# A change to a kernel

A Trainium2 kernel in Tile for eight cores. Each change is traced through the code before it is run; then its result is given, and at the end why.

## The inputs

From the reference program:

~~~python
kernel_name = 'mk_adj_preln_d2_adj_r2_1636cf'
~~~

The reference program's inputs, by name, type and shape, before any split over the cores:

~~~text
x: bfloat16 [4096, 128]
adj: bfloat16 [4096, 4096]
L0_gnn_embed: bfloat16 [128, 128]
L0_gnn_layer: bfloat16 [256, 128]
L0_gnn_embed_bias: bfloat16 [128]
L0_gnn_layer_bias: bfloat16 [128]
L1_gnn_weight: bfloat16 [128, 128]
L1_gnn_bias: bfloat16 [128]
~~~

## The kernel

This version passes the check below.

~~~python
import contextlib
import ml_dtypes
import numpy as np
import concourse.bass as bass
from concourse import mybir
F32 = mybir.dt.float32
BF16 = mybir.dt.bfloat16
U16 = mybir.dt.uint16
I32 = mybir.dt.int32
U32 = mybir.dt.uint32
AF = mybir.ActivationFunctionType
OP = mybir.AluOpType
AX = mybir.AxisListType
GROUPS = [list(range(8))]
LN_EPS = 1e-5
EPS = 1e-7
MAX_TANH = float(np.float32(1.0 - 1e-6))
MAX_TANH2 = float(np.float32(np.float64(np.float32(1.0 - 1e-6)) ** 2))
STEP = 640.0
BIG = 262144.0
SIGN = 32768.0
TINY = 1e-30
NEG_MIN = float(np.finfo(np.float32).min)
def input_shard_spec():
    c8 = ("core_a", "core_b", "hbm")
    return {"x": (c8, None), "adj": (c8, None)}
def bq(ap, n=128):
    return ap.unsqueeze(2).to_broadcast([128, 4, n])
def bf2(ap):
    return ap.unsqueeze(1).to_broadcast([128, 2, 4])
def bf(ap):
    return ap.unsqueeze(1).to_broadcast([128, 4, ap.shape[-1]])
def kernel(tc, ins, outs):
    nc = tc.nc
    V, S, G, T = nc.vector, nc.scalar, nc.gpsimd, nc.tensor
    x, adj = ins["x"], ins["adj"]
    out = outs[0]
    bf16 = ml_dtypes.bfloat16
    ident_np = np.eye(128, dtype=np.float32)
    tri_np = np.triu(np.full((128, 128), STEP, np.float32), 1) + BIG * ident_np
    const_d = nc.inline_tensor(np.concatenate([ident_np, tri_np], axis=1).astype(bf16), name="const_mats")
    p = np.arange(128)
    digit_np = np.where(p[:, None] // 16 == np.arange(8)[None, :], (p % 16 + 1)[:, None], 0)
    before_np = (p[:, None] < p[None, :]).astype(np.float32)
    limit_np = np.tile(np.repeat([32, 128, 256, 384], 4), (128, 1))
    slot_np = (4 + p[:, None] // 32 == np.arange(8)[None, :]).astype(np.float32)
    const2_np = np.concatenate([digit_np, before_np, np.ones((128, 128)), limit_np, slot_np], axis=1)
    count_d = nc.inline_tensor(np.tile(np.arange(1, 385), (128, 1)).astype(np.uint16), name="const_count")
    const2_d = nc.inline_tensor(const2_np.astype(np.float32).astype(bf16), name="const_rank")
    tab = nc.dram_tensor("pool_table", [4097, 128], BF16)
    with contextlib.ExitStack() as st:
        pool = st.enter_context(tc.sbuf_pool(name="sb", bufs=1))
        rot = st.enter_context(tc.sbuf_pool(name="rot", bufs=3))
        mkp = st.enter_context(tc.sbuf_pool(name="mkp", bufs=8))
        ps = st.enter_context(tc.psum_pool(name="ps", bufs=1))
        def sb(name, shape, dt=F32):
            return pool.tile(shape, dt, name=name)
        xs = sb("xs", [128, 4, 128], BF16)
        nc.sync.dma_start(out=xs[:], in_=x[:, :].rearrange("(p q) f -> p q f", q=4))
        cm = sb("cm", [128, 256], BF16)
        nc.scalar.dma_start(out=cm[:], in_=const_d[:, :])
        ident, tri = cm[:, 0:128], cm[:, 128:256]
        we = sb("we", [128, 128], BF16)
        nc.scalar.dma_start(out=we[:], in_=ins["L0_gnn_embed"][:, :])
        b1 = sb("b1", [128, 128], BF16)
        G.dma_start(out=b1[:], in_=ins["L0_gnn_embed_bias"][:].partition_broadcast(128))
        an = [pool.tile([128, 4, 512], BF16, tag=f"an{c}", name=f"an{c}") for c in range(8)]
        adjr = adj[:, :].rearrange("(p q) j -> p q j", q=4)
        for c in range(8):
            nc.sync.dma_start(out=an[c][:], in_=adjr[:, :, c * 512 : (c + 1) * 512])
        wl = sb("wl", [128, 2, 128], BF16)
        G.dma_start(out=wl[:], in_=ins["L0_gnn_layer"][:, :].rearrange("(c k) f -> k c f", c=2))
        b2 = sb("b2", [128, 128], BF16)
        G.dma_start(out=b2[:], in_=ins["L0_gnn_layer_bias"][:].partition_broadcast(128))
        b3 = sb("b3", [128, 1], BF16)
        wg = sb("wg", [128, 128], BF16)
        cm2 = sb("cm2", [128, 288], BF16)
        digit, before, ones2 = cm2[:, 0:8], cm2[:, 8:136], cm2[:, 136:264]
        limit, slot = cm2[:, 264:280], cm2[:, 280:288]
        count = sb("count", [128, 384], U16)
        ones = sb("ones", [128, 1], BF16)
        V.memset(ones[:], 1.0)
        hot = sb("hot", [128, 1])
        V.memset(hot[:], 0.5)
        ex = sb("ex", [128, 4])
        V.memset(ex[:], -0.5)
        nbig = sb("nbig", [128, 1])
        V.memset(nbig[:], -(BIG - SIGN))
        zrow = sb("zrow", [1, 128], BF16)
        V.memset(zrow[:], 0.0)
        accw = sb("accw", [128, 1024], BF16)
        accd = sb("accd", [128, 512], BF16)
        V.memset(accw[:], 0.0)
        V.memset(accd[:], 0.0)
        at = sb("at", [128, 32, 512], BF16)
        w16 = sb("w16", [128, 32, 512], U16)
        uid = [0]
        def sc(shape=(128, 4)):
            uid[0] += 1
            return pool.tile(list(shape), F32, name=f"sc{uid[0]}")
        def tt(in0, in1, op, shape=(128, 4)):
            o = sc(shape)
            V.tensor_tensor(out=o[:], in0=in0, in1=in1, op=op)
            return o
        def ts(in0, s1, op0, s2=None, op1=None):
            o = sc()
            if op1 is None:
                V.tensor_scalar(out=o[:], in0=in0, scalar1=s1, scalar2=None, op0=op0)
            else:
                V.tensor_scalar(out=o[:], in0=in0, scalar1=s1, scalar2=s2, op0=op0, op1=op1)
            return o
        def stt(in0, s, in1, op0, op1):
            o = sc()
            V.scalar_tensor_tensor(out=o[:], in0=in0, scalar=s, in1=in1, op0=op0, op1=op1)
            return o
        def rowstats(src, mv, q):
            st6 = sc((128, 6))
            V.bn_stats(out=st6[:], in_=src)
            V.bn_aggr(out=mv[:, q], in_=st6[:])
        def rowstats4(srcs, mv):
            st6 = sc((128, 4, 6))
            for q in range(4):
                V.bn_stats(out=st6[:, q], in_=srcs[q])
            for q in range(4):
                V.bn_aggr(out=mv[:, q], in_=st6[:, q])
        def gather(tags, name, srcs):
            dsts = [pool.tile([128, 8, 256], BF16, tag=tags[k], name=f"{name}_{k}") for k in range(2)]
            with tc.collective(replica_groups=GROUPS, shared_outs=[d[:] for d in dsts], sems=2) as cc:
                incs = [
                    cc.remote_dma_broadcast_einops(dsts[k][:], srcs[k][:].rearrange("p q f -> p (q f)"), remote_sem=cc.sems[k], repeat="R p f -> S p R f")
                    for k in range(2)
                ]
                for k in range(2):
                    cc.wait_inc(cc.sems[k], incs[k], acquire=[dsts[k][:]])
            return dsts
        half_tiles = [4 * r + q for half in range(2) for r in range(8) for q in (2 * half, 2 * half + 1)]
        def block(gs, t):
            r, q = divmod(t, 4)
            return gs[q // 2][:, r, (q % 2) * 128 : (q % 2 + 1) * 128]
        def bias_col(w, b, name):
            junk = pool.tile([128, 128], F32, tag="jk", name=name + "_j")
            col = sb(name + "_c", [128, 1])
            V.scalar_tensor_tensor(out=junk[:], in0=w, scalar=1.0, in1=b[:], op0=OP.mult, op1=OP.mult, accum_out=col[:])
            colb = sb(name + "_cb", [128, 1], BF16)
            V.tensor_copy(out=colb[:], in_=col[:])
            return colb
        def sumsq(b, name):
            junk = pool.tile([128, 128], F32, tag="jk", name=name + "_j")
            col = sb(name, [128, 1])
            V.scalar_tensor_tensor(out=junk[:], in0=b[:], scalar=1.0, in1=b[:], op0=OP.mult, op1=OP.mult, accum_out=col[:])
            colp = sb(name + "p", [128, 1])
            V.tensor_scalar(out=colp[:], in0=col[:], scalar1=1.0, scalar2=None, op0=OP.add)
            return col, colp
        def warm(func):
            junk = sc((128, 1))
            S.activation(junk[:], hot[:], func)
        tr_count = [0]
        def at_tr(n, _=None):
            r, u = divmod(n, 2)
            tag = "tp" if tr_count[0] % 5 in (0, 3) else "xr"
            tr_count[0] += 1
            tpa = ps.tile([128, 1024], BF16, tag=tag, bufs=2 if tag == "tp" else 3, name="tpa")
            for v in range(2):
                for q in range(4):
                    src = an[r][:, q].rearrange("p (k s) -> p s k", s=4)[:, 2 * u + v]
                    T.transpose(tpa[:, v * 512 + q * 128 : v * 512 + (q + 1) * 128], src, ident)
            return tpa
        def at_ev(n, tpa, eng):
            dst = at[:, 2 * n : 2 * n + 2].rearrange("p t i -> p (t i)")
            if eng == "a":
                S.copy(dst, tpa[:])
            else:
                V.tensor_copy(out=dst, in_=tpa[:])
        smc = ps.tile([128, 256], F32, tag="sm", bufs=1, name="smc")
        cnt = smc[:, 16:144].rearrange("p (q t) -> p q t", q=4)
        mks = {}
        def mask(r):
            mk = mkp.tile([128, 4, 512], BF16, name="mk")
            V.tensor_scalar(
                out=mk[:].rearrange("p t i -> p (t i)"),
                in0=at[:, 4 * r : 4 * r + 4].rearrange("p t i -> p (t i)"),
                scalar1=0.0, scalar2=None, op0=OP.not_equal,
            )
            mks[r] = mk
        xrs = {}
        def rank_mm(t):
            mk = mks[t // 4]
            xr = ps.tile([128, 512], F32, tag="xr", bufs=3, name="xr")
            T.matmul(xr[:], lhsT=tri, rhs=mk[:, t % 4], start=True, stop=True)
            for q in range(4):
                T.matmul(cnt[:, q, t : t + 1], lhsT=mk[:, t % 4, q * 128 : (q + 1) * 128], rhs=ones[:], start=True, stop=True)
            xrs[t] = xr
        def rank_ev(t, eng):
            xr = xrs.pop(t)
            if eng == "a":
                S.activation(w16[:, t], xr[:], AF.Relu, bias=nbig[:])
            else:
                V.tensor_scalar(out=w16[:, t], in0=xr[:], scalar1=BIG - SIGN, scalar2=0.0, op0=OP.subtract, op1=OP.max)
        m1 = {}
        def first_mask(r):
            m1[r] = pool.tile([128, 4, 512], BF16, tag=f"an{r}", name=f"m1_{r}")
            V.tensor_scalar(
                out=m1[r][:].rearrange("p t i -> p (t i)"),
                in0=w16[:, 4 * r : 4 * r + 4].rearrange("p t i -> p (t i)"),
                scalar1=SIGN, scalar2=None, op0=OP.is_equal,
            )
        cds_ps = []
        def codes(t):
            if not cds_ps:
                for k in range(2):
                    cds_ps.append(ps.tile([128, 2, 256], F32, tag="tp", bufs=2, name=f"cd{k}"))
            r, qj = divmod(t, 4)
            for q in range(4):
                dst = cds_ps[q // 2][:, q % 2].rearrange("p (r o s) -> p r o s", r=8, s=4)[:, r, :, qj]
                T.matmul(dst, lhsT=w16[:, t, q * 128 : (q + 1) * 128].bitcast(BF16), rhs=digit, start=True, stop=True)
        queue = list(range(32))
        order = []
        def fill_mm(k=1):
            for _ in range(k):
                if queue:
                    t = queue.pop(0)
                    rank_mm(t)
                    order.append(t)
        pending_codes = []
        def fill_ev(eng):
            if order:
                t = order.pop(0)
                rank_ev(t, eng)
                pending_codes.append(t)
        def fill_codes(keep=2):
            while len(pending_codes) > keep:
                codes(pending_codes.pop(0))
        PE, ACT, DVE = mybir.EngineType.PE, mybir.EngineType.Activation, mybir.EngineType.DVE
        with tc.manual_schedule(engines={PE, ACT, DVE, mybir.EngineType.Pool}):
            warm(AF.Ln)
            h = sb("h", [128, 4, 128], BF16)
            sqj = sb("sqj", [128, 4, 128])
            mv, s2u, gg, rs, rs2 = sc((128, 4, 2)), sc(), sc(), sc(), sc()
            rowstats4([xs[:, q] for q in range(4)], mv)
            for q in range(4):
                V.tensor_scalar(out=h[:, q], in0=xs[:, q], scalar1=mv[:, q, 0:1], scalar2=0.0, op0=OP.subtract, op1=OP.max)
                S.activation(sqj[:, q], h[:, q], AF.Square, accum_out=s2u[:, q : q + 1])
            vpe = ts(mv[:, :, 1], LN_EPS, OP.add)
            tp = ps.tile([128, 512], BF16, tag="acc", bufs=1, name="tp")
            for q in range(4):
                T.transpose(tp[:, q * 128 : (q + 1) * 128], h[:, q], ident)
            hT = pool.tile([128, 512], BF16, tag="hT", name="hT")
            V.tensor_copy(out=hT[:], in_=tp[:])
            V.reciprocal(rs2[:], vpe[:])
            junk = ps.tile([128, 512], F32, tag="acc", bufs=1, name="junk")
            def keep_warm(k):
                for _ in range(k):
                    T.matmul(junk[:, 0:256], lhsT=ident, rhs=cm[:, 0:256], start=True, stop=True)
            g = ps.tile([128, 4, 128], F32, tag="w", bufs=1, name="g")
            for q in range(4):
                T.matmul(g[:, q], lhsT=hT[:, q * 128 : (q + 1) * 128], rhs=we[:], start=True, stop=True)
            ta0 = at_tr(0)
            ta1 = at_tr(1)
            s2h = tt(s2u[:], rs2[:], OP.mult)
            lo = ts(s2h[:], EPS * EPS, OP.max)
            cl = ts(s2h[:], EPS * EPS, OP.max, MAX_TANH2, OP.min)
            rn, l1, l2 = sc(), sc(), sc()
            G.tensor_tensor(out=rn[:], in0=lo[:], in1=ex[:], op=OP.pow)
            G.tensor_tensor(out=rs[:], in0=vpe[:], in1=ex[:], op=OP.pow)
            for q in range(4):
                S.activation(sqj[:, q], g[:, q], AF.Square, accum_out=gg[:, q : q + 1])
            at_ev(0, ta0, "v")
            eb = bias_col(we[:], b1, "eb")
            y1, y1p = sumsq(b1, "y1")
            for q in range(4):
                T.matmul(smc[:, q : q + 1], lhsT=hT[:, q * 128 : (q + 1) * 128], rhs=eb[:], start=True, stop=True)
            ta2 = at_tr(2)
            keep_warm(3)
            S.activation(l2[:], cl[:], AF.Ln, bias=1.0, scale=-1.0)
            ggc = ts(gg[:], TINY, OP.max)
            rgg = sc()
            G.tensor_tensor(out=rgg[:], in0=ggc[:], in1=ex[:], op=OP.pow)
            n = stt(rn[:], 1.0 / MAX_TANH, cl[:], OP.max, OP.mult)
            S.activation(l1[:], n[:], AF.Ln, bias=1.0)
            warm(AF.Tanh)
            kr = tt(rn[:], rs[:], OP.mult)
            kg = tt(kr[:], ggc[:], OP.mult)
            gbs = sc()
            V.tensor_copy(out=gbs[:], in_=smc[:, 0:4])
            ta = stt(l2[:], -0.5, l1[:], OP.mult, OP.add)
            tk = tt(ta[:], kg[:], OP.mult)
            at_ev(1, ta1, "v")
            ta3 = at_tr(3)
            keep_warm(3)
            nv = tt(tk[:], rgg[:], OP.mult)
            th = sc()
            S.activation(th[:], nv[:], AF.Tanh)
            warm(AF.Ln)
            at_ev(2, ta2, "a")
            ta4 = at_tr(4)
            keep_warm(8)
            ta5 = at_tr(5)
            keep_warm(8)
            ta6 = at_tr(6)
            keep_warm(8)
            ta7 = at_tr(7)
            keep_warm(8)
            def mob(th, rgg, gb, y2, y2p):
                s = tt(th[:], rgg[:], OP.mult)
                x2 = tt(th[:], th[:], OP.mult)
                a0 = stt(s[:], 2.0, gb[:], OP.mult, OP.mult)
                den = stt(x2[:], y2[:], a0[:], OP.mult, OP.add)
                be = ts(x2[:], -1.0, OP.mult, 1.0, OP.add)
                dc = ts(den[:], 1.0, OP.add, EPS, OP.max)
                a1 = ts(a0[:], y2p[:], OP.add)
                rd = sc()
                V.reciprocal(rd[:], dc[:])
                al = tt(s[:], a1[:], OP.mult)
                return al, be, rd, den, a1, x2
            al, be, rd, den, a1, x2 = mob(th, rgg, gbs, y1, y1p)
            q1 = stt(x2[:], -1.0, a1[:], OP.add, OP.add)
            qd = stt(den[:], 1.0, q1[:], OP.add, OP.mult)
            r2 = tt(rd[:], rd[:], OP.mult)
            w2 = tt(qd[:], r2[:], OP.mult)
            low = ts(w2[:], EPS * EPS, OP.max)
            clw = ts(w2[:], EPS * EPS, OP.max, MAX_TANH2, OP.min)
            rnw, l1w, l2w = sc(), sc(), sc()
            G.tensor_tensor(out=rnw[:], in0=low[:], in1=ex[:], op=OP.pow)
            t1 = pool.tile([128, 4, 128], F32, tag="t1", name="t1")
            t2 = pool.tile([128, 4, 128], F32, tag="t2", name="t2")
            for q in (2, 3):
                S.activation(t2[:, q], b1[:], AF.Copy, scale=be[:, q : q + 1])
            S.activation(l2w[:], clw[:], AF.Ln, bias=1.0, scale=-1.0)
            for q in range(4):
                if q < 2:
                    V.tensor_scalar(out=t2[:, q], in0=b1[:], scalar1=be[:, q : q + 1], scalar2=None, op0=OP.mult)
                V.scalar_tensor_tensor(out=t1[:, q], in0=g[:, q], scalar=al[:, q : q + 1], in1=t2[:, q], op0=OP.mult, op1=OP.add)
            nw = stt(rnw[:], 1.0 / MAX_TANH, clw[:], OP.max, OP.mult)
            S.activation(l1w[:], nw[:], AF.Ln, bias=1.0)
            rl0 = tt(rd[:], rnw[:], OP.mult)
            tw = stt(l2w[:], -0.5, l1w[:], OP.mult, OP.add)
            rl = tt(rl0[:], tw[:], OP.mult)
            v0 = [pool.tile([128, 2, 128], BF16, tag=f"v0_{k}", name=f"v0_{k}") for k in range(2)]
            for q in range(4):
                if q % 2:
                    S.activation(v0[q // 2][:, q % 2], t1[:, q], AF.Copy, scale=rl[:, q : q + 1])
                else:
                    V.tensor_scalar(out=v0[q // 2][:, q % 2], in0=t1[:, q], scalar1=rl[:, q : q + 1], scalar2=None, op0=OP.mult)
            g0 = gather(("ga0", "ga1"), "g0", v0)
            G.dma_start(out=b3[:], in_=ins["L1_gnn_bias"][:].unsqueeze(1))
            G.dma_start(out=cm2[:], in_=const2_d[:, :])
            G.dma_start(out=wg[:], in_=ins["L1_gnn_weight"][:, :])
            G.dma_start(out=count[:], in_=count_d[:, :])
            G.dma_start(out=tab[0:1, :], in_=zrow[:])
            mt = ps.tile([128, 512], F32, tag="acc", bufs=1, name="mt")
            ahead = [3, 4, 5, 6, 7]
            tas = dict(zip(ahead, (ta3, ta4, ta5, ta6, ta7)))
            waiting = [8, 10, 12, 14, 9, 11, 13, 15]
            steps = ahead + waiting
            for k, n in enumerate(steps[:9]):
                at_ev(n, tas.pop(n), "a" if k % 5 in (1, 3) else "v")
                if waiting:
                    m = waiting.pop(0)
                    tas[m] = at_tr(m)
            l1b = bias_col(wl[:, 0], b2, "l1b")
            l2b = bias_col(wl[:, 1], b2, "l2b")
            y2, y2p = sumsq(b2, "y2")
            hq1 = sb("hq1", [128, 4, 128])
            ss1 = sc()
            rest = steps[9:]
            for k, t in enumerate(half_tiles):
                T.matmul(mt[:], lhsT=block(g0, t), rhs=at[:, t], start=(k == 0), stop=(k == 31))
                if k in (1, 4, 7, 10) and rest:
                    n = rest.pop(0)
                    at_ev(n, tas.pop(n), "a" if len(rest) % 2 else "v")
                if k == 12:
                    for r in range(8):
                        mask(r)
                if k == 14:
                    for q in range(4):
                        T.matmul(smc[:, 4 + q : 5 + q], lhsT=hT[:, q * 128 : (q + 1) * 128], rhs=l1b[:], start=True, stop=True)
                    hq1p = ps.tile([128, 4, 128], F32, tag="w", bufs=1, name="hq1p")
                    for q in range(4):
                        T.matmul(hq1p[:, q], lhsT=hT[:, q * 128 : (q + 1) * 128], rhs=wl[:, 0], start=True, stop=True)
                    for q in range(4):
                        S.activation(hq1[:, q], hq1p[:, q], AF.Copy, scale=rs[:, q : q + 1])
                    warm(AF.Tanh)
                if 16 <= k <= 27 and k % 2 == 0:
                    fill_mm()
                    fill_ev("a")
            gl1 = tt(smc[:, 4:8], rs[:], OP.mult)
            mT = pool.tile([128, 512], BF16, tag="mT", name="mT")
            msq = pool.tile([128, 512], BF16, tag="msq", name="msq")
            S.activation(msq[:], mt[:], AF.Square)
            S.copy(mT[:], mt[:])
            for q in range(4):
                T.matmul(smc[:, 8 + q : 9 + q], lhsT=msq[:, q * 128 : (q + 1) * 128], rhs=ones[:], start=True, stop=True)
            mc = ts(smc[:, 8:12], TINY, OP.max)
            rm = sc()
            G.tensor_tensor(out=rm[:], in0=mc[:], in1=ex[:], op=OP.pow)
            mq = ps.tile([128, 4, 128], F32, tag="w", bufs=1, name="mq")
            for q in range(4):
                T.matmul(mq[:, q], lhsT=mT[:, q * 128 : (q + 1) * 128], rhs=wl[:, 1], start=True, stop=True)
            for q in range(4):
                T.matmul(smc[:, 12 + q : 13 + q], lhsT=mT[:, q * 128 : (q + 1) * 128], rhs=l2b[:], start=True, stop=True)
            rootm = tt(mc[:], rm[:], OP.mult)
            thm = sc()
            S.activation(thm[:], rootm[:], AF.Tanh)
            warm(AF.Ln)
            th2 = tt(thm[:], thm[:], OP.mult)
            ram = tt(thm[:], rm[:], OP.mult)
            nc2 = tt(th2[:], s2h[:], OP.add)
            gb2 = tt(smc[:, 12:16], ram[:], OP.mult)
            fill_mm(3)
            loc = ts(nc2[:], EPS * EPS, OP.max)
            clc = ts(nc2[:], EPS * EPS, OP.max, MAX_TANH2, OP.min)
            rnc, l1c, l2c = sc(), sc(), sc()
            G.tensor_tensor(out=rnc[:], in0=loc[:], in1=ex[:], op=OP.pow)
            S.activation(l2c[:], clc[:], AF.Ln, bias=1.0, scale=-1.0)
            t1 = pool.tile([128, 4, 128], F32, tag="t1", name="t1b")
            t2 = pool.tile([128, 4, 128], F32, tag="t2", name="t2b")
            qv = sb("qv", [128, 4, 128])
            gg2 = sc()
            for q in range(4):
                V.scalar_tensor_tensor(out=qv[:, q], in0=mq[:, q], scalar=ram[:, q : q + 1], in1=hq1[:, q], op0=OP.mult, op1=OP.add)
            for q in range(4):
                V.scalar_tensor_tensor(out=t1[:, q], in0=qv[:, q], scalar=1.0, in1=qv[:, q], op0=OP.mult, op1=OP.mult, accum_out=gg2[:, q : q + 1])
                if q == 1:
                    ncl = stt(rnc[:], 1.0 / MAX_TANH, clc[:], OP.max, OP.mult)
            S.activation(l1c[:], ncl[:], AF.Ln, bias=1.0)
            warm(AF.Tanh)
            ggq = ts(gg2[:], TINY, OP.max)
            rgq = sc()
            G.tensor_tensor(out=rgq[:], in0=ggq[:], in1=ex[:], op=OP.pow)
            gb2 = tt(gb2[:], gl1[:], OP.add)
            kc = tt(rnc[:], ggq[:], OP.mult)
            tcn = stt(l2c[:], -0.5, l1c[:], OP.mult, OP.add)
            tkc = tt(tcn[:], kc[:], OP.mult)
            nv2 = tt(tkc[:], rgq[:], OP.mult)
            thq = sc()
            S.activation(thq[:], nv2[:], AF.Tanh)
            fill_ev("a")
            al2, be2, rd2, _, _, _ = mob(thq, rgq, gb2, y2, y2p)
            for q in range(4):
                S.activation(t2[:, q], b2[:], AF.Copy, scale=be2[:, q : q + 1])
            for k in range(8):
                fill_ev("a")
                fill_codes(1)
                fill_mm()
            x1 = sb("x1", [128, 4, 128])
            h1 = [pool.tile([128, 2, 128], BF16, tag=f"v0_{k}", name=f"h1_{k}") for k in range(2)]
            mv1 = sc((128, 4, 2))
            for q in range(4):
                V.scalar_tensor_tensor(out=t1[:, q], in0=qv[:, q], scalar=al2[:, q : q + 1], in1=t2[:, q], op0=OP.mult, op1=OP.add)
            for q in range(4):
                V.scalar_tensor_tensor(out=x1[:, q], in0=t1[:, q], scalar=rd2[:, q : q + 1], in1=xs[:, q], op0=OP.mult, op1=OP.add)
            rowstats4([x1[:, q] for q in range(4)], mv1)
            vpe1 = ts(mv1[:, :, 1], LN_EPS, OP.add)
            rs1 = sc()
            G.tensor_tensor(out=rs1[:], in0=vpe1[:], in1=ex[:], op=OP.pow)
            for q in range(4):
                V.tensor_scalar(out=t1[:, q], in0=x1[:, q], scalar1=mv1[:, q, 0:1], scalar2=0.0, op0=OP.subtract, op1=OP.max)
            for q in range(4):
                V.tensor_scalar(out=h1[q // 2][:, q % 2], in0=t1[:, q], scalar1=rs1[:, q : q + 1], scalar2=None, op0=OP.mult)
            g1 = gather(("gb0", "gb1"), "g1", h1)
            k = 0
            while queue or order:
                fill_ev("v" if k % 2 else "a")
                k += 1
                fill_codes()
                fill_mm()
            fill_codes(0)
            ut = ps.tile([128, 512], F32, tag="acc", bufs=1, name="ut")
            for k, t in enumerate(half_tiles):
                T.matmul(ut[:], lhsT=block(g1, t), rhs=at[:, t], start=(k == 0), stop=(k == 31))
            cds = pool.tile([128, 4, 256], F32, tag="cds", name="cds")
            S.activation(cds[:, 0:2], cds_ps[0][:], AF.Copy, scale=-(2.0**122))
            S.activation(cds[:, 2:4], cds_ps[1][:], AF.Copy, scale=-(2.0**122))
            cmx = sb("cmx", [128, 4, 32])
            V.tensor_copy(out=cmx[:], in_=cnt)
            some = sb("some", [128, 4, 32])
            V.tensor_scalar(out=some[:], in0=cmx[:], scalar1=1.0, scalar2=None, op0=OP.min)
            deg, nonempty = sc(), sc()
            V.tensor_reduce(out=deg[:], in_=cmx[:], axis=AX.X, op=OP.add)
            V.tensor_reduce(out=nonempty[:], in_=some[:], axis=AX.X, op=OP.add)
            mx1 = sc((128, 1))
            V.tensor_reduce(out=mx1[:], in_=cmx[:], axis=AX.XY, op=OP.max)
            mx8 = sb("mx8", [128, 32])
            ix8 = sb("ix8", [128, 32], U32)
            for q in range(4):
                V.max(out=mx8[:, q * 8 : q * 8 + 8], in_=cds[:, q])
            for q in range(4):
                V.max_index(out=ix8[:, q * 8 : q * 8 + 8], in_max=mx8[:, q * 8 : q * 8 + 8], in_values=cds[:, q])
            mi = sb("mi", [128, 32], I32)
            V.tensor_copy(out=mi[:], in_=mx8[:])
            ix3 = sb("ix3", [128, 32], U32)
            V.tensor_scalar(out=ix3[:], in0=ix8[:], scalar1=3, scalar2=None, op0=OP.bitwise_and)
            base = sb("base", [128, 32])
            V.tensor_scalar(out=base[:], in0=ix8[:], scalar1=16.0, scalar2=-3.0, op0=OP.mult, op1=OP.add)
            dg = sb("dg", [128, 5, 32], I32)
            for k in range(5):
                V.tensor_scalar(out=dg[:, k], in0=mi[:], scalar1=5 * k, scalar2=31, op0=OP.logical_shift_right, op1=OP.bitwise_and)
            V.scalar_tensor_tensor(out=base[:], in0=ix3[:], scalar=-15.0, in1=base[:], op0=OP.mult, op1=OP.add)
            cand = sb("cand", [128, 5, 32])
            V.scalar_tensor_tensor(out=cand[:], in0=dg[:], scalar=4.0, in1=base[:].unsqueeze(1).to_broadcast([128, 5, 32]), op0=OP.mult, op1=OP.add)
            V.scalar_tensor_tensor(out=cand[:], in0=dg[:], scalar=0.0, in1=cand[:], op0=OP.is_gt, op1=OP.mult)
            J = sb("J", [128, 4, 8])
            for q in range(4):
                V.max(out=J[:, q], in_=cand[:, :, q * 8 : q * 8 + 8])
            has = sb("has", [128, 4, 8])
            V.tensor_scalar(out=has[:], in0=J[:], scalar1=0.0, scalar2=None, op0=OP.is_gt)
            ind = sb("ind", [128, 4, 4], BF16)
            V.tensor_copy(out=ind[:, 0], in_=has[:, :, 4])
            for k, (lo_, hi_) in enumerate(((2, 4), (1, 2), (0, 1))):
                V.tensor_tensor(out=ind[:, k + 1], in0=has[:, :, lo_], in1=has[:, :, hi_], op=OP.subtract)
            jh = sb("jh", [128, 4, 2, 8], BF16)
            V.tensor_copy(out=jh[:, :, 0], in_=J[:])
            V.tensor_tensor(out=jh[:, :, 1], in0=J[:], in1=jh[:, :, 0], op=OP.subtract)
            b3f = sb("b3f", [128, 1])
            V.tensor_copy(out=b3f[:], in_=b3[:])
            for r in range(4):
                first_mask(r)
            degb = ts(deg[:], 0.0, OP.is_equal, NEG_MIN, OP.mult)
            x1d = sb("x1d", [128, 4, 128])
            V.tensor_tensor(out=x1d[:], in0=x1[:], in1=bq(degb[:]), op=OP.add)
            uT = pool.tile([128, 512], BF16, tag="mT", name="uT")
            pT = pool.tile([128, 512], BF16, tag="msq", name="pT")
            pr = [sb(f"pr{k}", [128, 256], BF16) for k in range(2)]
            prw = pool.tile([128, 512], BF16, tag="hT", name="prw")
            zps, pts = [], []
            for hf in range(2):
                hs = slice(hf * 256, (hf + 1) * 256)
                S.copy(uT[:, hs], ut[:, hs])
                zp = ps.tile([128, 256], F32, tag="w" if hf == 0 else "xr", bufs=1 if hf == 0 else 3, name="zp")
                T.matmul(zp[:], lhsT=wg[:], rhs=uT[:, hs], start=True, stop=True)
                if hf == 0:
                    V.tensor_scalar(out=pT[:, hs], in0=zp[:], scalar1=b3f[:], scalar2=0.0, op0=OP.add, op1=OP.max)
                else:
                    S.activation(pT[:, hs], zp[:], AF.Relu, bias=b3f[:])
            for hf in range(2):
                pt = ps.tile([128, 256], BF16, tag="xr", bufs=3, name="pt")
                for q in range(2):
                    T.transpose(pt[:, q * 128 : (q + 1) * 128], pT[:, hf * 256 + q * 128 : hf * 256 + (q + 1) * 128], ident)
                if hf == 0:
                    V.tensor_copy(out=pr[0][:], in_=pt[:])
                    V.tensor_copy(out=prw[:, 0:256], in_=pr[0][:])
                else:
                    S.copy(pr[1][:], pt[:])
                    S.copy(prw[:, 256:512], pr[1][:])
            table = tab[1:4097, :].rearrange("(R p q) f -> p R (q f)", R=8, q=4)
            g2 = [pool.tile([128, 8, 256], BF16, tag=f"ga{k}", name=f"g2_{k}") for k in range(2)]
            with tc.collective(replica_groups=GROUPS, shared_outs=[g2[0][:], table, g2[1][:]], sems=3) as cc:
                incs = []
                for dst, src, sem in ((g2[0][:], pr[0][:], 0), (table, prw[:], 1), (g2[1][:], pr[1][:], 2)):
                    incs.append(cc.remote_dma_broadcast_einops(dst, src, remote_sem=cc.sems[sem], repeat="R p f -> S p R f"))
                for dst, sem in ((g2[0][:], 0), (table, 1), (g2[1][:], 2)):
                    cc.wait_inc(cc.sems[sem], incs[sem], acquire=[dst])
            pos = smc[:, 144:160]
            indf = ind[:].rearrange("p c q -> p (c q)")
            T.matmul(pos, lhsT=before, rhs=indf, start=True, stop=False)
            for k in range(15):
                T.matmul(smc[:, 145 + k : 160], lhsT=ones2, rhs=indf[:, k : k + 1].to_broadcast([128, 15 - k]), start=False, stop=(k == 14))
            later = tt(deg[:], nonempty[:], OP.subtract)
            found = sc()
            V.tensor_reduce(out=found[:], in_=has[:], axis=AX.X, op=OP.add)
            pp = sc((128, 16))
            V.scalar_tensor_tensor(out=pp[:], in0=pos, scalar=1.0, in1=indf, op0=OP.add, op1=OP.mult)
            pe = sc()
            V.tensor_reduce(out=pe[:], in_=pp[:].rearrange("p (c q) -> p q c", c=4), axis=AX.X, op=OP.add)
            fl = sb("fl", [128, 25])
            V.tensor_tensor(out=fl[:, 9:25], in0=pp[:], in1=limit, op=OP.is_gt)
            X = sb("X", [128, 4, 384], BF16)
            for q in range(4):
                V.tensor_scalar(out=X[:, q], in0=count[:], scalar1=pe[:, q : q + 1], scalar2=None, op0=OP.is_equal)
            V.tensor_tensor(out=fl[:, 0:4], in0=found[:], in1=later[:], op=OP.not_equal)
            V.tensor_scalar(out=fl[:, 4:8], in0=mx8[:].rearrange("p (q k) -> p q k", q=4)[:, :, 0], scalar1=float(2**24), scalar2=None, op0=OP.is_ge)
            V.tensor_scalar(out=fl[:, 8:9], in0=mx1[:], scalar1=6.0, scalar2=None, op0=OP.is_gt)
            f1b = sb("f1b", [128, 1], BF16)
            V.tensor_reduce(out=f1b[:], in_=fl[:], axis=AX.X, op=OP.max)
            XP = sb("XP", [128, 4, 4, 32], BF16)
            V.tensor_copy(out=XP[:], in_=X[:, :, 0:32].unsqueeze(2).to_broadcast([128, 4, 4, 32]))
            jc = smc[:, 160:224].rearrange("p (e k) -> p e k", e=4)
            for e in range(4):
                for q in range(4):
                    lhsT = X[:, q, e * 128 : (e + 1) * 128] if e < 3 else XP[:, q].rearrange("p s e -> p (s e)")
                    T.matmul(jc[:, e], lhsT=lhsT, rhs=jh[:, q].rearrange("p a k -> p (a k)"), start=(q == 0), stop=(q == 3))
            T.matmul(smc[:, 224:225], lhsT=ones2, rhs=f1b[:], start=True, stop=True)
            jcs = sc((128, 4, 16))
            V.tensor_copy(out=jcs[:], in_=jc)
            okb = sc((128, 1))
            V.tensor_scalar(out=okb[:], in0=smc[:, 224:225], scalar1=0.0, scalar2=None, op0=OP.is_equal)
            V.tensor_tensor(out=jcs[:, :, 0:8], in0=jcs[:, :, 0:8], in1=jcs[:, :, 8:16], op=OP.add)
            idxc = sb("idxc", [128, 3, 8], I32)
            idxp = sb("idxp", [128, 1], I32)
            jsel = sc((128, 8))
            jsum = sc((128, 1))
            V.scalar_tensor_tensor(out=jsel[:], in0=jcs[:, 3, 0:8], scalar=okb[:], in1=slot, op0=OP.mult, op1=OP.mult, accum_out=jsum[:])
            V.tensor_scalar(out=idxc[:], in0=jcs[:, 0:3, 0:8], scalar1=okb[:], scalar2=None, op0=OP.mult)
            V.tensor_copy(out=idxp[:], in_=jsum[:])
            nok = sc((128, 1))
            V.tensor_scalar(out=nok[:], in0=okb[:], scalar1=-1.0, scalar2=1.0, op0=OP.mult, op1=OP.add)
            mx1b = sb("mx1b", [128, 1], BF16)
            V.tensor_tensor(out=mx1b[:], in0=mx1[:], in1=nok[:], op=OP.mult)
            def fetch(name, idx):
                dst = sb(name, [128, 128], BF16)
                G.indirect_dma_start(out=dst[:], out_offset=None, in_=tab[:, :], in_offset=bass.IndirectOffsetOnAxis(ap=idx, axis=0))
                return dst
            gp = fetch("gp", idxp[:])
            ga = [fetch(f"fa{k}", idxc[:, 0, k : k + 1]) for k in range(4)]
            gb = [fetch(f"fb{k}", idxc[:, 1, k : k + 1]) for k in range(2)]
            gd = fetch("fd", idxc[:, 2, 0:1])
            XT = sb("XT", [128, 3, 512], BF16)
            for e in range(3):
                xtp = ps.tile([128, 512], BF16, tag="xr", bufs=3, name="xtp")
                for q in range(4):
                    T.transpose(xtp[:, q * 128 : (q + 1) * 128], X[:, q, e * 128 : (e + 1) * 128], ident)
                S.copy(XT[:, e], xtp[:])
            mxt = ps.tile([1, 128], BF16, tag="acc", bufs=1, name="mxt")
            T.transpose(mxt[:], mx1b[:], ident)
            mxi = sb("mxi", [1, 1], I32)
            V.tensor_reduce(out=mxi[:], in_=mxt[:], axis=AX.X, op=OP.max)
            for r in range(4, 8):
                first_mask(r)
            def first_mm(t, tag, bufs):
                w = ps.tile([128, 512], F32, tag=tag, bufs=bufs, name="pw")
                r, q = divmod(t, 4)
                T.matmul(w[:], lhsT=g2[q // 2][:, r, (q % 2) * 128 : (q % 2 + 1) * 128], rhs=m1[r][:, q], start=True, stop=True)
                return w
            def direct(w):
                V.tensor_tensor(out=accd[:], in0=w[:], in1=accd[:], op=OP.max)
            for k in range(0, 32, 8):
                grp = half_tiles[k : k + 8]
                if k == 16:
                    gpt = ps.tile([128, 128], BF16, tag="acc", bufs=1, name="gpt")
                    T.transpose(gpt[:], gp[:], ident)
                if k == 24:
                    gpb = ps.tile([32, 128], BF16, tag="acc", bufs=1, name="gpb")
                    T.transpose(gpb[:], gpm[:], ident)
                for j in range(3):
                    cp = rot.tile([128, 1024], BF16, tag="cp", name="cp")
                    for v in range(2):
                        w = first_mm(grp[2 * j + v], "xr", 3)
                        S.copy(cp[:, v * 512 : (v + 1) * 512], w[:])
                    V.tensor_tensor(out=accw[:], in0=cp[:], in1=accw[:], op=OP.max)
                    if j < 2:
                        direct(first_mm(grp[6 + j], "tp", 2))
                if k == 16:
                    gpm = sb("gpm", [128, 32], BF16)
                    V.tensor_reduce(out=gpm[:], in_=gpt[:].rearrange("f (s e) -> f e s", s=4), axis=AX.X, op=OP.max)
                    V.tensor_tensor(out=ga[0][:], in0=ga[0][:], in1=ga[1][:], op=OP.max)
                    V.tensor_tensor(out=ga[2][:], in0=ga[2][:], in1=ga[3][:], op=OP.max)
                    V.tensor_tensor(out=gb[0][:], in0=gb[0][:], in1=gb[1][:], op=OP.max)
                    V.tensor_tensor(out=ga[0][:], in0=ga[0][:], in1=ga[2][:], op=OP.max)
                if k == 24:
                    V.tensor_tensor(out=ga[0][0:32], in0=gpb[:], in1=ga[0][0:32], op=OP.max)
                    V.tensor_tensor(out=accd[:], in0=accw[:, 0:512], in1=accd[:], op=OP.max)
            et = ps.tile([128, 512], F32, tag="w", bufs=1, name="et")
            for e, src in enumerate((gb[0], gd, ga[0])):
                T.matmul(et[:], lhsT=src[:], rhs=XT[:, (1, 2, 0)[e]], start=(e == 0), stop=(e == 2))
            V.tensor_tensor(out=accd[:], in0=accw[:, 512:1024], in1=accd[:], op=OP.max)
            direct(et)
        thr = sb("thr", [128, 1])
        V.memset(thr[:], SIGN + STEP)
        nmax = nc.values_load(mxi[0:1, 0:1], min_val=0, max_val=128)
        with tc.If(nmax > 1):
            with tc.For_i(1, nmax, 1):
                for t in range(32):
                    mr = rot.tile([128, 512], BF16, tag="cp", name="mr")
                    V.tensor_scalar(out=mr[:], in0=w16[:, t], scalar1=thr[:], scalar2=None, op0=OP.is_equal)
                    w = ps.tile([128, 512], F32, tag="xr", bufs=3, name="pw2")
                    T.matmul(w[:], lhsT=block(g2, t), rhs=mr[:], start=True, stop=True)
                    V.tensor_tensor(out=accd[:], in0=w[:], in1=accd[:], op=OP.max)
                V.tensor_scalar(out=thr[:], in0=thr[:], scalar1=STEP, scalar2=None, op0=OP.add)
        outr = out[:, :].rearrange("(r p q) f -> p r q f", r=8, q=4)
        ogs = []
        os_ = []
        for hf in range(2):
            fp = ps.tile([128, 2, 128], BF16, tag="tp", bufs=2, name="fp")
            for q in range(2):
                T.transpose(fp[:, q], accd[:, (2 * hf + q) * 128 : (2 * hf + q + 1) * 128], ident)
            o = sb(f"o{hf}", [128, 2, 128], BF16)
            V.tensor_tensor(out=o[:], in0=fp[:], in1=x1d[:, 2 * hf : 2 * hf + 2], op=OP.add)
            os_.append(o)
            ogs.append(pool.tile([128, 8, 256], BF16, tag=("gb0", "gb1")[hf], name=f"og{hf}"))
        with tc.collective(replica_groups=GROUPS, shared_outs=[ogs[0][:], ogs[1][:]], sems=2) as cc:
            incs = [
                cc.remote_dma_broadcast_einops(ogs[k][:], os_[k][:].rearrange("p q f -> p (q f)"), remote_sem=cc.sems[k], repeat="R p f -> S p R f")
                for k in range(2)
            ]
            for k in range(2):
                cc.wait_inc(cc.sems[k], incs[k], acquire=[ogs[k][:]])
        for hf in range(2):
            nc.sync.dma_start(out=outr[:, :, 2 * hf : 2 * hf + 2], in_=ogs[hf][:].rearrange("p r (q f) -> p r q f", q=2))
~~~

## The check

Each version is built for the chip and then run in the instruction-level simulator with its race detector on. The run must end, and the outputs must be finite and agree with the reference within bounds. A version can fail by a data race, a semaphore race, a deadlock, NaN or inf, wrong values, a read of memory that it has not written, or a refusal by the build. The simulator fills memory that was never written with NaN and refuses most reads of bytes that still belong to an earlier tile. Tile gives a tile its slot at its first write; tiles of one tag take their slots in the order in which the code first writes them, while other ready work may be reordered; a deadlock over slots is found when the kernel is built.

## Change 1, to the kernel above

~~~diff
--- before.py
+++ after.py
@@ -78,8 +78,9 @@
         digit, before, ones2 = cm2[:, 0:8], cm2[:, 8:136], cm2[:, 136:264]
         limit, slot = cm2[:, 264:280], cm2[:, 280:288]
         count = sb("count", [128, 384], U16)
-        ones = sb("ones", [128, 1], BF16)
-        V.memset(ones[:], 1.0)
+        ones16 = sb("ones16", [128, 16], BF16)
+        V.memset(ones16[:], 1.0)
+        ones = ones16[:, 0:1]
         hot = sb("hot", [128, 1])
         V.memset(hot[:], 0.5)
         ex = sb("ex", [128, 4])
@@ -188,7 +189,8 @@
             xr = ps.tile([128, 512], F32, tag="xr", bufs=3, name="xr")
             T.matmul(xr[:], lhsT=tri, rhs=mk[:, t % 4], start=True, stop=True)
             for q in range(4):
-                T.matmul(cnt[:, q, t : t + 1], lhsT=mk[:, t % 4, q * 128 : (q + 1) * 128], rhs=ones[:], start=True, stop=True)
+                n = min(16, 32 - t)
+                T.matmul(cnt[:, q, t : t + n], lhsT=mk[:, t % 4, q * 128 : (q + 1) * 128], rhs=ones16[:, 0:n], start=True, stop=True)
             xrs[t] = xr
         def rank_ev(t, eng):
             xr = xrs.pop(t)
@@ -357,6 +359,12 @@
                 if waiting:
                     m = waiting.pop(0)
                     tas[m] = at_tr(m)
+                if k == 0:
+                    mask(0)
+                    mask(1)
+                if k in (2, 4, 6, 8):
+                    fill_mm()
+                    fill_ev("a")
             l1b = bias_col(wl[:, 0], b2, "l1b")
             l2b = bias_col(wl[:, 1], b2, "l2b")
             y2, y2p = sumsq(b2, "y2")
@@ -369,7 +377,7 @@
                     n = rest.pop(0)
                     at_ev(n, tas.pop(n), "a" if len(rest) % 2 else "v")
                 if k == 12:
-                    for r in range(8):
+                    for r in range(2, 8):
                         mask(r)
                 if k == 14:
                     for q in range(4):
@@ -380,16 +388,18 @@
                     for q in range(4):
                         S.activation(hq1[:, q], hq1p[:, q], AF.Copy, scale=rs[:, q : q + 1])
                     warm(AF.Tanh)
-                if 16 <= k <= 27 and k % 2 == 0:
+                if k in (18, 20, 22, 24):
                     fill_mm()
                     fill_ev("a")
+            fill_mm()
             gl1 = tt(smc[:, 4:8], rs[:], OP.mult)
             mT = pool.tile([128, 512], BF16, tag="mT", name="mT")
             msq = pool.tile([128, 512], BF16, tag="msq", name="msq")
             S.activation(msq[:], mt[:], AF.Square)
             S.copy(mT[:], mt[:])
-            for q in range(4):
-                T.matmul(smc[:, 8 + q : 9 + q], lhsT=msq[:, q * 128 : (q + 1) * 128], rhs=ones[:], start=True, stop=True)
+            fill_ev("a")
+            for q in range(4):
+                T.matmul(smc[:, 8 + q : 9 + q], lhsT=msq[:, q * 128 : (q + 1) * 128], rhs=ones, start=True, stop=True)
             mc = ts(smc[:, 8:12], TINY, OP.max)
             rm = sc()
             G.tensor_tensor(out=rm[:], in0=mc[:], in1=ex[:], op=OP.pow)
@@ -398,6 +408,10 @@
                 T.matmul(mq[:, q], lhsT=mT[:, q * 128 : (q + 1) * 128], rhs=wl[:, 1], start=True, stop=True)
             for q in range(4):
                 T.matmul(smc[:, 12 + q : 13 + q], lhsT=mT[:, q * 128 : (q + 1) * 128], rhs=l2b[:], start=True, stop=True)
+            fill_mm(1)
+            fill_ev("a")
+            fill_mm(2)
+            fill_codes(0)
             rootm = tt(mc[:], rm[:], OP.mult)
             thm = sc()
             S.activation(thm[:], rootm[:], AF.Tanh)
@@ -406,12 +420,14 @@
             ram = tt(thm[:], rm[:], OP.mult)
             nc2 = tt(th2[:], s2h[:], OP.add)
             gb2 = tt(smc[:, 12:16], ram[:], OP.mult)
-            fill_mm(3)
             loc = ts(nc2[:], EPS * EPS, OP.max)
             clc = ts(nc2[:], EPS * EPS, OP.max, MAX_TANH2, OP.min)
             rnc, l1c, l2c = sc(), sc(), sc()
             G.tensor_tensor(out=rnc[:], in0=loc[:], in1=ex[:], op=OP.pow)
             S.activation(l2c[:], clc[:], AF.Ln, bias=1.0, scale=-1.0)
+            fill_ev("a")
+            fill_mm(1)
+            fill_codes(0)
             t1 = pool.tile([128, 4, 128], F32, tag="t1", name="t1b")
             t2 = pool.tile([128, 4, 128], F32, tag="t2", name="t2b")
             qv = sb("qv", [128, 4, 128])
@@ -429,8 +445,12 @@
             G.tensor_tensor(out=rgq[:], in0=ggq[:], in1=ex[:], op=OP.pow)
             gb2 = tt(gb2[:], gl1[:], OP.add)
             kc = tt(rnc[:], ggq[:], OP.mult)
+            fill_ev("a")
             tcn = stt(l2c[:], -0.5, l1c[:], OP.mult, OP.add)
             tkc = tt(tcn[:], kc[:], OP.mult)
+            fill_ev("v")
+            fill_mm(2)
+            fill_codes(0)
             nv2 = tt(tkc[:], rgq[:], OP.mult)
             thq = sc()
             S.activation(thq[:], nv2[:], AF.Tanh)
@@ -439,9 +459,9 @@
             for q in range(4):
                 S.activation(t2[:, q], b2[:], AF.Copy, scale=be2[:, q : q + 1])
             for k in range(8):
+                fill_mm()
                 fill_ev("a")
                 fill_codes(1)
-                fill_mm()
             x1 = sb("x1", [128, 4, 128])
             h1 = [pool.tile([128, 2, 128], BF16, tag=f"v0_{k}", name=f"h1_{k}") for k in range(2)]
             mv1 = sc((128, 4, 2))
@@ -460,10 +480,10 @@
             g1 = gather(("gb0", "gb1"), "g1", h1)
             k = 0
             while queue or order:
+                fill_mm()
                 fill_ev("v" if k % 2 else "a")
                 k += 1
                 fill_codes()
-                fill_mm()
             fill_codes(0)
             ut = ps.tile([128, 512], F32, tag="acc", bufs=1, name="ut")
             for k, t in enumerate(half_tiles):
@@ -628,9 +648,6 @@
                 if k == 16:
                     gpt = ps.tile([128, 128], BF16, tag="acc", bufs=1, name="gpt")
                     T.transpose(gpt[:], gp[:], ident)
-                if k == 24:
-                    gpb = ps.tile([32, 128], BF16, tag="acc", bufs=1, name="gpb")
-                    T.transpose(gpb[:], gpm[:], ident)
                 for j in range(3):
                     cp = rot.tile([128, 1024], BF16, tag="cp", name="cp")
                     for v in range(2):
@@ -646,9 +663,10 @@
                     V.tensor_tensor(out=ga[2][:], in0=ga[2][:], in1=ga[3][:], op=OP.max)
                     V.tensor_tensor(out=gb[0][:], in0=gb[0][:], in1=gb[1][:], op=OP.max)
                     V.tensor_tensor(out=ga[0][:], in0=ga[0][:], in1=ga[2][:], op=OP.max)
-                if k == 24:
-                    V.tensor_tensor(out=ga[0][0:32], in0=gpb[:], in1=ga[0][0:32], op=OP.max)
-                    V.tensor_tensor(out=accd[:], in0=accw[:, 0:512], in1=accd[:], op=OP.max)
+            gpb = ps.tile([32, 128], BF16, tag="acc", bufs=1, name="gpb")
+            T.transpose(gpb[:], gpm[:], ident)
+            V.tensor_tensor(out=accd[:], in0=accw[:, 0:512], in1=accd[:], op=OP.max)
+            V.tensor_tensor(out=ga[0][0:32], in0=gpb[:], in1=ga[0][0:32], op=OP.max)
             et = ps.tile([128, 512], F32, tag="w", bufs=1, name="et")
             for e, src in enumerate((gb[0], gd, ga[0])):
                 T.matmul(et[:], lhsT=src[:], rhs=XT[:, (1, 2, 0)[e]], start=(e == 0), stop=(e == 2))
~~~

### Trace

1. The hunks in order.
 a. `ones` [128,1] becomes column 0 of `ones16` [128,16], BF16, 32 bytes per partition.
 b. `rank_mm` writes `cnt[:, q, t : t + n]` with n = min(16, 32 - t), in the `smc` bank.
 c. The `steps[:9]` loop gains `mask(0)`, `mask(1)` at k=0 and `fill_mm(); fill_ev("a")` at k=2,4,6,8. Each pair takes a PSUM tile of tag `xr` (bufs=3).
 d. `mask(r)` at k=12 now covers r=2..7.
 e. The rank fills in the mt loop move to k=18,20,22,24, with one `fill_mm` after it.
 f. Fills are added through the second layer, `fill_codes(0)` among them (tag `tp`), and `fill_mm(3)` is removed.
 g. Two loops now put `fill_mm` before `fill_ev`.
 h. `gpb` and its two maxima move after the pooling loop (tag `acc`).

2. Hunk a. `V.memset(ones16[:], 1.0)` writes all 16 columns before any reader. The remaining users are `rhs=ones16[:, 0:n]` and `rhs=ones`, and both lie inside the tile. The bias and sumsq helpers do not use `ones`. This closes.

3. Hunk b: do the wide writes spoil a count? t=0 writes columns 0..15 of each q, t=10 writes 10..25, and t=31 writes one column (n=1). The range never passes column 31 of its q, so it stays in `smc[:, 16:144]`. `queue.pop(0)` yields t in ascending order, so the last writer of column t is `rank_mm(t)`. Every write has `start=True`. The Trainium skill's PSUM page states that such a matmul overwrites, and that PSUM writes land in issue order. `cmx` reads only after the queue is drained. No accumulating group is open in `smc` then, since `pos` comes later. Values hold.

4. Hunk c, masks. `mask(0)` reads `at[:, 0:4]`, written by `at_ev(0)` and `at_ev(1)`. `mask(1)` reads `at[:, 4:8]`, written by `at_ev(2)` and by `at_ev(3)`, which is steps[0] and precedes it at k=0. Ranks 0 to 3 use only `mks[0]`. This closes.

5. Hunk c, slots. The tag in `at_tr` is `tp` when `tr_count` % 5 is 0 or 3. Calls 0..7 are tiles n=0..7: tp, xr, xr, tp, xr, tp, xr, xr. Calls 8..15 are n=8,10,12,14,9,11,13,15: tp, xr, tp, xr, xr, tp, xr, tp. Before the loop, n=0,1,2 are evacuated. Live `xr` tiles are therefore 4, 6 and 7, which fills all three slots; live `tp` tiles are 3 and 5.

6. Loop, first trips, with the engine "a" for k % 5 in (1, 3).
 k=0: V evacuates 3; 8 takes tp.
 k=1: ACT evacuates 4; 10 takes xr.
 k=2: V evacuates 5; 12 takes tp. Then `rank_mm(0)` needs an `xr` slot while 6, 7 and 10 hold all three, and `rank_ev(0)` follows on ACT.
 Is this already a cycle? `at_ev(6)` (k=3) and `at_ev(10)` (k=6) are on ACT behind `rank_ev(0)`. `at_ev(7)` is at k=4 on V, and V has nothing before it that needs rank 0: only `at_ev(3)`, the masks and `at_ev(5)`. A free-pool allocator gives the slot of 7 to rank 0. This one can pass.

7. k=3: ACT runs `rank_ev(0)`, then `at_ev(6)`; 14 takes xr.
 k=4: V has evacuated 7; 9 takes xr (call 12, 12 % 5 = 2). Live `xr` tiles are now 10, 14 and 9. In the same trip comes `fill_mm()`, which is `rank_mm(1)` and asks for a fourth `xr` tile, and `fill_ev("a")`, which is `rank_ev(1)` on ACT. `order` holds only 1, since 0 was popped at k=2.

8. Who can free a slot for `rank_mm(1)`?
 Tile 10 is steps[6]: k=6, 6 % 5 = 1, ACT.
 Tile 14 is steps[8]: k=8, 8 % 5 = 3, ACT.
 Tile 9 is rest[0], evacuated in the mt loop at k=1 with `"a" if len(rest) % 2`. After the pop `rest` has three entries, so ACT again.
 All three evacuations stand on ACT after `rank_ev(1)`. That activation reads the `xr` tile which `rank_mm(1)` has yet to write.

9. Does some line break the cycle? The block is under `tc.manual_schedule(engines={PE, ACT, DVE, ...})`, whose hand interleaving of PE and ACT lines has a purpose only if those engines keep code order. Under that order ACT stops at `rank_ev(1)`, PE stops at `rank_mm(1)`, and no DVE line releases any of the three tiles. First writes of tag `xr` keep code order, so 10, 14 and 9 all precede rank 1 and cannot step aside. The cycle would open only if the scheduler could lift `at_ev(10)` over `rank_ev(1)` on ACT. The version before asked for rank tiles only from mt-loop k=16, after the last evacuation at k=10, so it never met this.

10. Remaining hunks. In e to g the outstanding ranks after the mt loop run 1, 0, 1, 0, 2, 1, 2, 1, 0, 2, 1, then alternate 2 and 1, within three slots. The `cds_ps` tiles take both `tp` slots after every transpose tile of that tag has been evacuated. `codes(t)` pops only from `pending_codes`, so `w16[:, t]` has been written. Nothing there adds a second cycle.

11. Hunk h. `gpm` is written at k=16, and `gpt` has been read by its reduce before `gpb` takes the `acc` slot. The first half of `accw` is folded after the last group, and the second half after `et`. `ga[0][0:32]` is updated before the `et` matmul reads it. This closes.

12. Weighing: counts, masks, codes and the moved `gpb` all hold. The slot cycle at k=4 does not depend on timing, only on ACT and PE keeping code order, and slot deadlocks are found at build time before any value exists. The forecast is a deadlock over tag `xr`, with `rank_ev(1)` ahead of the evacuations of tiles 10, 14 and 9. The remaining doubt is whether the scheduler may reorder ACT inside the manual block.

Verdict before the run: it deadlocks (chance of passing: 12 in 100).

### Result

The version deadlocked.

~~~text
concourse.bass_interp.DeadlockException: Deadlock detected!
Tile xr_503 (needed by I-504, InstMatmult from kernel.py::190) is waiting for a slot of tag 'xr' (without tag= or offset=, a tile's tag is its name) of pool 'ps' (bufs=3); all of that tag's slots are held by tpa_457, tpa_484, tpa_494.
If the tiles on a line above must be live at the same time, raise bufs= for their tag or give some of them another tag.
Core 0, ins I-505, InstMatmult from kernel.py::193 deadlocked waiting for instruction I-504, InstMatmult from kernel.py::190 to start in instruction I-505
Core 0, ins I-506, InstMatmult from kernel.py::193 deadlocked waiting for instruction I-505, InstMatmult from kernel.py::193 to start in instruction I-506
Core 0, ins I-507, InstMatmult from kernel.py::193 deadlocked waiting for instruction I-505, InstMatmult from kernel.py::193 to start in instruction I-507
Core 0, ins I-509, InstActivation from kernel.py::198 deadlocked waiting for instruction I-504, InstMatmult from kernel.py::190 to complete in instruction I-509
Core 0, ins I-512, InstMatmult from kernel.py::167 deadlocked waiting for instruction I-508, InstMatmult from kernel.py::193 to start in instruction I-512
Core 0, ins I-513, InstMatmult from kernel.py::167 deadlocked waiting for instruction I-512, InstMatmult from kernels/tile
~~~

## Trying a fix

Step 8 found it: `xr_503` with I-504 is `rank_mm(1)` at k=4, I-509 its `rank_ev`; `tpa_457`, `tpa_484` and `tpa_494` are tiles 10, 14 and 9. The repair issues each pair before that trip's `at_tr`, which also covers the same slip at k=6.

~~~diff
--- before.py
+++ after.py
@@ -357,4 +357,7 @@
             for k, n in enumerate(steps[:9]):
                 at_ev(n, tas.pop(n), "a" if k % 5 in (1, 3) else "v")
+                if k in (2, 4, 6, 8):
+                    fill_mm()
+                    fill_ev("a")
                 if waiting:
                     m = waiting.pop(0)
@@ -363,7 +366,4 @@
                     mask(0)
                     mask(1)
-                if k in (2, 4, 6, 8):
-                    fill_mm()
-                    fill_ev("a")
             l1b = bias_col(wl[:, 0], b2, "l1b")
             l2b = bias_col(wl[:, 1], b2, "l2b")
~~~

At k=4, 6 and 8 at most two `xr` tiles stay live after the evacuation, so the rank takes the third slot and `rank_ev` frees it for 9 or 13. At k=2 rank 0 still waits for tile 7, which DVE frees without it. Later fills hold at most two rank tiles, and the counts keep their last writers. A hidden fault in the second layer's new order is the remaining risk, a small one. Chance of passing: 88 in 100.

The patched version passed the check.

The run confirms that issuing each pair before that trip's `at_tr` removes the cycle, and that the later hunks pass beside it; none was tested alone, and the patched version was not run on a chip. The patch cures the fault and keeps every fill. In it, at k=4 and k=6 the transposes of tiles 9 and 13 stand on PE behind a rank's matmuls and wait for a slot of `xr`.

## Why change 1 failed

The rule comes from the message and the code: a tile waits until a slot of its own tag is freed. If every release of that tag waits, through engine order or through data, for the waiter's own write, the slot never comes. Here every release stands behind the waiter's consumer on ACT. Before the change no rank asked for `xr` until mt-loop k=16, when every transpose tile of that tag had been evacuated.

On a chip. The build stops while the instructions are being ordered, so no program exists and nothing reaches a chip.

The trace in hindsight. Steps 5 to 9 decided it, and they name the reported cycle. In step 9 the "only if" is too narrow: lifting the ACT copy of tile 14 or of tile 9 over `rank_ev(1)` would free a slot of `xr` as well as lifting `at_ev(10)`.

Step 9 rested on an inference that ACT and PE keep code order inside the manual block. The failing run bears it out, since I-509 stayed ahead of the copies. Step 6's reading that rank 0 gets the slot of tile 7 also holds, because the tile that waits is rank 1's, tiles 14 and 9, first written after rank 0's, hold slots, and the copies of tiles 6 and 10 stand on ACT behind `rank_ev(0)`. The wide counts of step 3 and the moved `gpb` of step 11 stand unchanged in the patched version, which passed.

To carry over. When a fill that takes a tile of a shared tag is moved within a hand-ordered block, list the tiles holding that tag's slots at each trip and the engine that releases each one. If all slots are held and every release waits, through engine order or through data, for the new tile's write, the slots deadlock; releases that all stand on one engine after the new tile's own consumer are one such case.
